# A change to a kernel

A Trainium2 kernel in Tile. Each change is traced through the code before it is run; then its result is given, and at the end why.

## The inputs

The reference program's inputs, by name, type and shape:

~~~text
L0_attn_a_x: float32 [4, 1024, 256]
L0_attn_a_kernel: float32 [3, 16, 256, 64]
L0_attn_a_WO: float32 [1, 1024, 256]
L0_attn_b_w_down_q: float32 [128, 256]
L0_attn_b_w_down_kv: float32 [128, 256]
L0_attn_b_w_up_q: float32 [1024, 128]
L0_attn_b_w_up_k: float32 [1024, 128]
L0_attn_b_w_up_v: float32 [1024, 128]
L0_attn_b_w_out: float32 [256, 1024]
L0_attn_b_ln_scale: float32 [256]
L0_attn_b_ln_bias: float32 [256]
L0_ffn_w1: float32 [256, 1024]
L0_ffn_b1: float32 [1024]
L0_ffn_w2: float32 [1024, 256]
L0_ffn_b2: float32 [256]
~~~

## The kernel

This version passes the check below. Lines that stand in the diff are not repeated here, as marked.

~~~python
from contextlib import ExitStack
import concourse.bass as bass
import concourse.tile as tile
from concourse import mybir
from concourse.bass import ts
from concourse.masks import make_identity
from concourse._compat import with_exitstack
F32 = mybir.dt.float32
AF = mybir.ActivationFunctionType
ALU = mybir.AluOpType
AX = mybir.AxisListType
PSUM = bass.MemoryType.PSUM
P = 128
B, S, D = 4, 1024, 256
H, DH = 16, 64
F = 1024
NC = D // P
NT = S // P
NF = F // P
QB = 512
NQB = S // QB
TQ = QB // P
SQ = 32
NG = P // SQ
HB = 2
# ... lines 26 to 31 stand in the diff
def hybrid_block_kernel(
    ctx: ExitStack,
    tc: tile.TileContext,
    x, wqkv_a, wo_a, wdq, wdkv, wuq, wuk, wuv, wo_b, ln_s, ln_b, w1, b1, w2, b2,
    rope_cos, rope_sin, out,
):
    nc = tc.nc
    ctx.enter_context(tc.manual_schedule())
    const = ctx.enter_context(tc.tile_pool(name="const", bufs=1))
# ... lines 41 to 46 stand in the diff
    for h in range(NQB):
        nc.sync.dma_start(xs[0][:, ts(h, TQ), :], xv[0, :, ts(h, TQ), :])
    ident = const.tile([P, P], F32, name="ident")
    make_identity(nc, ident)
    eps = const.tile([P, 1], F32, name="eps")
    nc.vector.memset(eps, EPS)
# ... lines 53 to 61 stand in the diff
    def scaling(name, blocks, again=False):
        where = {}
        for b, qb in blocks:
            for t in range(TQ):
                where[b, qb * TQ + t] = len(where)
        m = len(where)
        mv = const.tile([P, m, 2], F32, name=f"{name}_mv")
        rstd = const.tile([P, m], F32, name=f"{name}_rstd")
        shift = const.tile([P, m], F32, name=f"{name}_shift")
        more = const.tile([P, m], F32, name=f"{name}_more") if again else None
        def measure(b, t):
            stats = small.tile([P, 6], F32, tag="stats", name="stats")
            nc.vector.bn_stats(stats, xs[b][:, t, :])
            nc.vector.bn_aggr(mv[:, where[b, t], :], stats)
        def finish():
            nc.scalar.activation(rstd, mv[:, :, 1], AF.Sqrt, bias=eps)
            nc.vector.reciprocal(rstd, rstd)
            if again:
                nc.vector.tensor_mul(more, mv[:, :, 1], rstd)
                nc.vector.tensor_mul(more, more, rstd)
                nc.scalar.activation(more, more, AF.Sqrt, bias=eps)
                nc.vector.reciprocal(more, more)
            nc.vector.tensor_mul(shift, mv[:, :, 0], rstd)
            nc.vector.tensor_scalar_mul(shift, shift, -1.0)
        def get(b, t):
            i = slice(where[b, t], where[b, t] + 1)
            return shift[:, i], rstd[:, i], more[:, i] if again else None
        return measure, finish, {k: (lambda k=k: get(*k)) for k in where}
    def standardize(dst, src, shift, rstd):
        nc.scalar.activation(dst, src, AF.Identity, scale=rstd, bias=shift)
    def transposed(dst, src, c, affine=None):
        tr = ps_mm.tile([P, TQ, P], F32, tag="mm", name="tr")
        for t in range(TQ):
            nc.tensor.transpose(tr[:, t, :], src[:, t, ts(c, P)], ident)
        trf = tr.rearrange("p t q -> p (t q)")
        if affine is None:
            nc.scalar.copy(dst[:, c, :], trf)
        else:
            nc.scalar.activation(
                dst[:, c, :], trf, AF.Identity,
                scale=affine[0][:, c : c + 1], bias=affine[1][:, c : c + 1],
            )
    def paired(out, parts, first=True, last=True):
        for i, (lhsT, rhs) in enumerate(parts):
            for j in range(2):
                nc.tensor.matmul(
# ... lines 108 to 130 stand in the diff
            g, qs = steps[s]
            qT, kT = tiles[g]["qT"], tiles[g]["kT"]
            for j in range(2):
                sc[s, j] = ps_sc.tile([P, S], F32, tag="sc", name="sc")
            for m in range(S // 512):
                for j in range(2):
                    rows = slice(j * DH, (j + 1) * DH)
                    nc.tensor.matmul(
                        sc[s, j][:, ts(m, 512)], qT()[rows, ts(qs, P)], kT()[rows, ts(m, 512)],
                        start=True, stop=True,
                    )
        def exponentials(s, j):
            if j == 0:
                probs[s] = pp.tile([P, NK, NG, SQ], F32, tag="p", name="p")
                total[s] = small.tile([P, 2], F32, tag="total", name="total")
            nmax = small.tile([P, 1], F32, tag="nmax", name="nmax")
            nc.vector.tensor_reduce(nmax, sc[s, j], AX.X, ALU.max, negate=True)
            nc.scalar.activation(
                probs[s][:, ts(j, NT)].rearrange("p k c i -> p (k c i)"), sc.pop((s, j)), AF.Exp,
                bias=nmax, accum_out=total[s][:, j : j + 1],
            )
        def invert(s):
            t = total.pop(s)
            nc.vector.reciprocal(t, t)
            nc.scalar.copy(
                probs[s][:, 2 * NT].rearrange("p (j c) i -> p j (c i)", j=2),
                t.unsqueeze(2).to_broadcast([P, 2, DH]),
            )
# ... lines 159 to 172 stand in the diff
            v = tiles[HB * h // NT]["v"]()
            if part == 0:
                av[h] = ps_mm.tile([P, HB * P], F32, tag="mm", name="av")
            half = range(part * NT // 2, (part + 1) * NT // 2)
            paired(
                av[h], [(v[:, k], [pT[h][:, :, :, j * NT + k, :] for j in range(2)]) for k in half],
                first=(part == 0), last=(part == 1),
            )
            if part == 1:
                got = tmp.tile([P, HB * P], F32, tag="sums", name="sums")
                nc.scalar.copy(got, av.pop(h))
                oT[h] = otp.tile([P, HB * P], F32, tag="oT", name="oT")
                nc.gpsimd.tensor_tensor(
                    oT[h].rearrange("p (q a i) -> p a q i", a=NG, i=SQ),
                    got.rearrange("p (a q i) -> p a q i", a=NG, i=SQ),
                    pT.pop(h)[:, :, :, 2 * NT, :],
                    op=ALU.mult,
                )
        def project(h):
            g, t0 = divmod(HB * h, NT)
# ... lines 193 to 357 stand in the diff
                    nc.scalar.mul(dst, pq, scale_a)
                else:
                    nc.scalar.copy(dst, pq)
            def values(m):
                if m == 0:
                    made["v"] = vp.tile([P, NT, P], F32, tag="v", name="v")
                pv = ps_mm.tile([P, 2, P], F32, tag="mm", name="pv")
# ... lines 365 to 414 stand in the diff
            work = []
            for qb in range(NQB):
# ... lines 417 to 436 stand in the diff
                work += [(10 * qb + t, lambda t=t, f=first: f(t)) for t in range(TQ)]
                work += [(10 * qb + t + 2, lambda t=t, f=second: f(t)) for t in range(TQ)]
                work += [(10 * qb + 7 + 2 * c, lambda c=c, f=turned: f(c)) for c in range(NC)]
                work += [(3 * NT + 1 - 2 * i, lambda i=i, f=down: f(i)) for i in range(2)]
# ... lines 441 to 449 stand in the diff
            def rotate(i, qb):
                name, cols = ("qT", "kT")[i], ts(qb, QB)
                if qb == 0:
                    made[name] = qkp.tile([P, S], F32, tag=name, name=name)
                straight, dst = made[i, qb], made[name][:, cols]
                nc.gpsimd.tensor_mul(dst, straight, cos_sb[:, cols])
                nc.gpsimd.tensor_mul(straight, straight, sin_sb[:, cols])
                for r in range(2):
                    nc.gpsimd.dma_start(dst[r::2], straight[1 - r :: 2], accum_op=ALU.add)
            def values(qb):
                if qb == 0:
                    made["v"] = vp.tile([P, NT, P], F32, tag="v", name="v")
# ... lines 462 to 468 stand in the diff
                for qb in range(NQB):
                    k = 3 - 4 * i + 2 * qb
# ... lines 471 to 479 stand in the diff
    inv_freq = 1.0 / base ** (np.arange(0, DH, 2, dtype=np.float32) / DH)
    freqs = np.outer(np.arange(S, dtype=np.float32), inv_freq)
    cos = np.concatenate([np.cos(freqs), np.cos(freqs)], -1)[:, ::2]
    sin = np.concatenate([np.sin(freqs), np.sin(freqs)], -1)[:, ::2]
    cos = np.repeat(cos.T, 2, axis=0)
    sin = np.repeat(sin.T, 2, axis=0)
    sin[1::2] *= -1.0
    return cos.astype(np.float32), sin.astype(np.float32)
def kernel(**inputs):
    import numpy as np
    import concourse.bacc as bacc
    from concourse.bass_utils import run_bass_kernel_spmd
    given = {k: np.asarray(v) for k, v in inputs.items()}
    a, b, f = "L0_attn_a_", "L0_attn_b_", "L0_ffn_"
    cos, sin = _rope_tables()
    laid = {
        "x": given[a + "x"].reshape(B * S, D),
        "wqkv_a": given[a + "kernel"].transpose(0, 2, 1, 3).reshape(3, D, F),
        "wo_a": given[a + "WO"][0].reshape(DH, H, D).transpose(1, 0, 2).reshape(F, D),
        "wdq": given[b + "w_down_q"].T,
        "wdkv": given[b + "w_down_kv"].T,
        "wuq": given[b + "w_up_q"].T,
        "wuk": given[b + "w_up_k"].T,
        "wuv": given[b + "w_up_v"].T,
        "wo_b": given[b + "w_out"].T,
        "ln_s": given[b + "ln_scale"],
        "ln_b": given[b + "ln_bias"],
        "w1": given[f + "w1"],
        "b1": given[f + "b1"],
        "w2": given[f + "w2"],
        "b2": given[f + "b2"],
        "rope_cos": cos,
        "rope_sin": sin,
    }
    nc = bacc.Bacc("TRN2", target_bir_lowering=False, num_devices=1)
    arrays, args = {}, []
    for name, v in laid.items():
        arrays[f"in_{name}"] = v = np.ascontiguousarray(v)
        args.append(
            nc.dram_tensor(f"in_{name}", v.shape, mybir.dt.from_np(v.dtype), kind="ExternalInput").ap()
        )
    args.append(nc.dram_tensor("out_0", (B * S, D), F32, kind="ExternalOutput").ap())
    with tile.TileContext(nc) as tc:
        hybrid_block_kernel(tc, *args)
    r = run_bass_kernel_spmd(nc, [arrays], core_ids=[0])
    return r.results[0]["out_0"].reshape(B, S, D)
~~~

## The check

Each version is built for the chip and then run in the instruction-level simulator with its race detector on. The run must end, and the outputs must be finite and agree with the reference within bounds. A version can fail by a data race, a semaphore race, a deadlock, NaN or inf, wrong values, a read of memory that it has not written, or a refusal by the build. The simulator fills memory that was never written with NaN and refuses most reads of bytes that still belong to an earlier tile. Tile gives a tile its slot at its first write; tiles of one tag take their slots in the order in which the code first writes them, while other ready work may be reordered; a deadlock over slots is found when the kernel is built.

## Change 1, to the kernel above

~~~diff
--- before.py
+++ after.py
@@ -26,6 +26,7 @@
 NHB = NT // HB
 LAG = 4
 NK = 2 * NT + 1
+SENT = NG * HB * NK * SQ
 POOL_DMA = 5
 EPS = 1e-5
 @with_exitstack
@@ -41,6 +42,10 @@
     small = ctx.enter_context(tc.tile_pool(name="small", bufs=6))
     ps_sc = ctx.enter_context(tc.tile_pool(name="ps_sc", bufs=3, space=PSUM))
     ps_mm = ctx.enter_context(tc.tile_pool(name="ps_mm", bufs=2, space=PSUM))
+    pool = lambda name, bufs: ctx.enter_context(tc.tile_pool(name=name, bufs=bufs))
+    pp, tp, ptp, otp, tmp = pool("p", 2), pool("T", 2), pool("pT", 2), pool("oT", 1), pool("tmp", 1)
+    lowp, highp, xnp, rp = pool("low", 2), pool("high", 2), pool("xn", 1), pool("rope", 2)
+    qkp, vp, wp, wop = pool("qk", 2), pool("v", 2), pool("wp", 2), pool("wo", 2)
     xv = x.rearrange("(b t p) d -> b p t d", p=P, t=NT)
     ov = out.rearrange("(b t p) d -> b p t d", p=P, t=NT)
     xs = [const.tile([P, NT, D], F32, tag=f"x{b}", name=f"x{b}") for b in range(B)]
@@ -53,9 +58,23 @@
     b1_sb = const.tile([P, NF], F32, name="b1_sb")
     lns_sb = const.tile([P, NC], F32, name="lns_sb")
     lnb_sb = const.tile([P, NC], F32, name="lnb_sb")
+    w1_sb = const.tile([P, NC, F], F32, name="w1_sb")
+    w2_sb = const.tile([P, NF, D], F32, name="w2_sb")
+    b2_sb = const.tile([P, D], F32, name="b2_sb")
+    wd_sb = const.tile([P, 2, NC, P], F32, name="wd_sb")
+    cos_sb = const.tile([P, S], F32, name="cos_sb")
+    sin_sb = const.tile([P, S], F32, name="sin_sb")
     def load_rest():
         for b in range(1, B):
             nc.sync.dma_start(xs[b], xv[b])
+        nc.gpsimd.dma_start(w1_sb, w1.rearrange("(c p) f -> p c f", p=P))
+        nc.gpsimd.dma_start(w2_sb, w2.rearrange("(c p) d -> p c d", p=P))
+        nc.gpsimd.dma_start(b2_sb, b2.partition_broadcast(P))
+        for i, w in enumerate((wdq, wdkv)):
+            nc.gpsimd.dma_start(wd_sb[:, i], w.rearrange("(c p) r -> p c r", p=P))
+        for j in range(2):
+            nc.gpsimd.dma_start(cos_sb[j * DH : (j + 1) * DH, :], rope_cos)
+            nc.gpsimd.dma_start(sin_sb[j * DH : (j + 1) * DH, :], rope_sin)
         nc.gpsimd.dma_start(b1_sb, b1.rearrange("(c p) -> p c", p=P))
         nc.gpsimd.dma_start(lns_sb, ln_s.rearrange("(c p) -> p c", p=P))
         nc.gpsimd.dma_start(lnb_sb, ln_b.rearrange("(c p) -> p c", p=P))
@@ -108,23 +127,26 @@
                     out[ts(j, DH)], lhsT[:, ts(j, DH)], rhs[j],
                     start=(first and i == 0), stop=(last and i == len(parts) - 1),
                 )
-    def attention(prep_batch, prep_pair, wo_sb, stack, others=()):
-        pool = lambda name, bufs: stack.enter_context(tc.tile_pool(name=name, bufs=bufs))
-        pp, tp, ptp, otp, tmp = pool("p", 2), pool("T", 2), pool("pT", 2), pool("oT", 2), pool("tmp", 1)
+    def attention(prep_batch, prep_pair, wo):
         pairs = [(b, pr) for b in range(B) for pr in range(NF)]
         steps = [(g, qs) for g in range(len(pairs)) for qs in range(NT)]
         n = len(steps)
-        pieces = {}
-        for k, f in others:
-            pieces.setdefault(k, []).append(f)
-        tiles = {}
+        pieces, first = {}, []
+        tiles, wos = {}, {}
+        def load_out(g):
+            wos[g] = wop.tile([P, D], F32, tag="wo", name="wo")
+            nc.gpsimd.dma_start(wos[g], wo[ts(pairs[g][1], P), :])
         for g, (b, pr) in enumerate(pairs):
-            if pr == 0:
-                for k, f in prep_batch(b):
-                    pieces.setdefault(NT * g - 4 * NT + k if g else -2, []).append(f)
-            tiles[g], work = prep_pair(b, pr)
+            for k, f in prep_batch(b) if pr == 0 else ():
+                first.append(f) if g == 0 else pieces.setdefault(NT * g - 4 * NT + k, []).append(f)
+            tiles[g], load, work = prep_pair(b, pr)
+            if g < 2:
+                first.insert(g, load)
+            else:
+                pieces.setdefault(NT * g - NT - 4, []).append(load)
+            pieces.setdefault(NT * g - 1, []).append(lambda g=g: load_out(g))
             for k, f in work:
-                pieces.setdefault(NT * g - NT + k if g else -2, []).append(f)
+                first.append(f) if g == 0 else pieces.setdefault(NT * g - NT + k, []).append(f)
         av = {}
         sc, probs, total, T, pT, oT = {}, {}, {}, {}, {}, {}
         def scores(s):
@@ -159,14 +181,18 @@
         def turn(s):
             h, q = divmod(s, HB)
             if q == 0:
-                T[h] = tp.tile([P, NG, HB, NK, SQ], F32, tag="T", name="T")
+                T[h] = tp.tile([P, SENT], F32, tag="T", name="T").rearrange(
+                    "p (c q k i) -> p c q k i", c=NG, q=HB, k=NK
+                )
             nc.vector.transpose(
                 T[h][:, :, q, :, :].rearrange("p c k i -> p k c i"), probs.pop(s)
             )
         squares = [(a, c) for a in range(NG) for c in range(NG)]
         def send(h, engine, which):
             if h not in pT:
-                pT[h] = ptp.tile([P, NG, HB, NK, SQ], F32, tag="pT", name="pT")
+                pT[h] = ptp.tile([P, SENT], F32, tag="pT", name="pT").rearrange(
+                    "p (a q k i) -> p a q k i", a=NG, q=HB, k=NK
+                )
             for a, c in which:
                 engine.dma_start(pT[h][ts(c, SQ), a], T[h][ts(a, SQ), c])
         def weigh(h, part):
@@ -193,165 +219,184 @@
             b, pr = pairs[g]
             po = ps_mm.tile([P, HB, D], F32, tag="mm", name="po")
             for t in range(HB):
-                paired(po[:, t, :], [(oT[h][:, ts(t, P)], [wo_sb[:, pr, :]] * 2)])
+                paired(po[:, t, :], [(oT[h][:, ts(t, P)], [wos[g]] * 2)])
             oT.pop(h)
             got = tmp.tile([P, HB, D], F32, tag="tmp", name="got")
             nc.scalar.copy(got, po)
             xd = xs[b][:, t0 : t0 + HB, :]
             nc.gpsimd.tensor_add(xd, xd, got)
-        for s in range(-2, n + LAG + 1):
-            h, part = divmod(s - LAG, HB)
-            ahead = 0 <= s + 1 < n
-            if 0 <= s < n:
-                invert(s)
-            if ahead:
-                scores(s + 1)
-                exponentials(s + 1, 0)
-            if part == 0 and 0 <= s // HB - 1 < n // HB:
-                send(s // HB - 1, nc.gpsimd, squares[len(squares) - POOL_DMA :])
-                T.pop(s // HB - 1)
-            if part == 0 and 0 <= h - 1 < n // HB:
-                project(h - 1)
-            if 0 <= h < n // HB:
-                weigh(h, part)
-            if ahead:
-                exponentials(s + 1, 1)
-            if 0 <= s < n:
-                turn(s)
-            if part == 1 and 0 <= s < n:
-                send(s // HB, nc.sync, squares[: len(squares) - POOL_DMA])
-            for f in pieces.get(s, ()):
-                f()
-    def ffn(store, behind=None):
-        with tc.tile_pool(name="fw", bufs=1) as fw, tc.tile_pool(name="fx", bufs=2) as fx, \
-                tc.tile_pool(name="fh", bufs=2) as fh, tc.tile_pool(name="fg", bufs=2) as fg:
-            w1_sb = fw.tile([P, NC, F], F32, name="w1_sb")
-            w2_sb = fw.tile([P, NF, D], F32, name="w2_sb")
-            b2_sb = fw.tile([P, D], F32, name="b2_sb")
-            nc.gpsimd.dma_start(b2_sb, b2.partition_broadcast(P))
-            nc.gpsimd.dma_start(w1_sb, w1.rearrange("(c p) f -> p c f", p=P))
-            nc.gpsimd.dma_start(w2_sb, w2.rearrange("(c p) d -> p c d", p=P))
-            blocks = [(b, qb) for b in range(B) for qb in range(NQB)]
-            factors = {}
-            def measure(which):
-                m = len(which) * TQ
-                stats = fw.tile([P, m, 6], F32, name=f"stats{which[0]}")
-                mv = fw.tile([P, m, 2], F32, name=f"mv{which[0]}")
-                rstd = fw.tile([P, m], F32, name=f"rstd{which[0]}")
-                for i, n in enumerate(which):
-                    b, qb = blocks[n]
+        def steps_with(others):
+            for k, f in others:
+                pieces.setdefault(k, []).append(f)
+            for s in range(-1, n + LAG + 1):
+                h, part = divmod(s - LAG, HB)
+                ahead = 0 <= s + 1 < n
+                if 0 <= s < n:
+                    invert(s)
+                if ahead:
+                    scores(s + 1)
+                    exponentials(s + 1, 0)
+                if part == 0 and 0 <= s // HB - 1 < n // HB:
+                    send(s // HB - 1, nc.gpsimd, squares[len(squares) - POOL_DMA :])
+                    T.pop(s // HB - 1)
+                if part == 0 and 0 <= h - 1 < n // HB:
+                    project(h - 1)
+                if 0 <= h < n // HB:
+                    weigh(h, part)
+                if ahead:
+                    exponentials(s + 1, 1)
+                if 0 <= s < n:
+                    turn(s)
+                if part == 1 and 0 <= s < n:
+                    send(s // HB, nc.sync, squares[: len(squares) - POOL_DMA])
+                for f in pieces.get(s, ()):
+                    f()
+        return first, steps_with
+    blocks = [(b, qb) for b in range(B) for qb in range(NQB)]
+    class Rows:
+        def __init__(self, name, sets, again=False):
+            self.finish, self.get, self.by = [], {}, {}
+            for i, which in enumerate(sets):
+                measure, finish, get = scaling(f"{name}{i}", which, again)
+                self.finish.append(finish)
+                self.get.update(get)
+                self.by.update({k: measure for k in get})
+        def measure(self, n, t):
+            b, t = blocks[n][0], blocks[n][1] * TQ + t
+            self.by[b, t](b, t)
+        def factors(self, n, t):
+            return self.get[blocks[n][0], blocks[n][1] * TQ + t]()
+    def ffn(rows, store):
+        xn, hT, gT, po = {}, {}, {}, {}
+        def normed(n):
+            b, qb = blocks[n]
+            xn[n] = xnp.tile([P, TQ, D], F32, tag="xn", name="xn")
+            for t in range(TQ):
+                xt = xs[b][:, qb * TQ + t, :]
+                standardize(xn[n][:, t, :], xt, *rows.factors(n, t)[:2])
+                nc.gpsimd.tensor_add(xt, xt, b2_sb)
+        def turned(n):
+            hT[n] = lowp.tile([P, NC, QB], F32, tag="low", name="hT")
+            for c in range(NC):
+                transposed(hT[n], xn[n], c)
+        def up(n, f):
+            if f == 0:
+                gT[n] = tp.tile([P, SENT], F32, tag="T", name="gT")[
+                    :, : NF * QB
+                ].rearrange("p (f q) -> p f q", f=NF)
+            ph = ps_sc.tile([P, QB], F32, tag="sc", name="ph")
+            for c in range(NC):
+                nc.tensor.matmul(
+                    ph, w1_sb[:, c, ts(f, P)], hT[n][:, c, :],
+                    start=(c == 0), stop=(c == NC - 1),
+                )
+            nc.scalar.activation(gT[n][:, f, :], ph, AF.Gelu, bias=b1_sb[:, f : f + 1])
+        def down(n, t):
+            b, qb = blocks[n]
+            if t % 2 == 0:
+                po[n] = ps_mm.tile([P, 2, D], F32, tag="mm", name="po")
+            for f in range(NF):
+                nc.tensor.matmul(
+                    po[n][:, t % 2, :], gT[n][:, f, ts(t, P)], w2_sb[:, f, :],
+                    start=(f == 0), stop=(f == NF - 1),
+                )
+            if t % 2:
+                t0 = qb * TQ + t - 1
+                xd = xs[b][:, t0 : t0 + 2, :]
+                nc.vector.tensor_add(xd, xd, po[n])
+                if store:
+                    nc.sync.dma_start(ov[b, :, t0 : t0 + 2, :], xd)
+        return normed, turned, up, down
+    def ffn_between(rows, store, n_steps, nxt=None, prologue=(), ramp=None):
+        normed, turned, up, down = ffn(rows, store)
+        prologue = list(prologue)
+        n = n_steps
+        ends = [(n - 20 + i, lambda i=i: rows.measure(i // TQ, i % TQ)) for i in range(2 * TQ)]
+        ends += [(n - 2, lambda: rows.finish[0]()), (n - 2, lambda: normed(0)), (n - 1, lambda: turned(0))]
+        ends += [(n - 1 + (0, 0, 0, 1, 2, 2, 3, 3)[f], lambda f=f: up(0, f)) for f in range(NF)]
+        ends += [(n, lambda: normed(1))]
+        ends += [(n + 1, lambda m=m, t=t: rows.measure(m, t)) for m in range(2, 6) for t in range(TQ)]
+        ends += [(n + 2, lambda: rows.finish[1]()), (n + 3, lambda: turned(1)), (n + 4, lambda: down(0, 0))]
+        def rest():
+            for t in range(1, TQ):
+                down(0, t)
+            for m in range(1, len(blocks)):
+                for f in range(NF):
+                    up(m, f)
+                    if f == 1 and m + 1 < len(blocks):
+                        normed(m + 1)
+                    if f == 2 and m == 1:
+                        for i in range(2 * TQ):
+                            rows.measure(6 + i // TQ, i % TQ)
+                    if f == 3 and nxt:
+                        for t in range(TQ):
+                            nxt.measure(m - 1, t) if m <= 6 else None
+                    if f == 4 and m == 3:
+                        rows.finish[2]()
+                        if nxt:
+                            nxt.finish[0]()
+                    for _ in range((0, 0, 0, 0, 1, 1, 2, 2)[m]):
+                        if prologue:
+                            prologue.pop(0)()
+                if m + 1 < len(blocks):
+                    turned(m + 1)
                     for t in range(TQ):
-                        nc.vector.bn_stats(stats[:, i * TQ + t, :], xs[b][:, qb * TQ + t, :])
-                        nc.vector.bn_aggr(mv[:, i * TQ + t, :], stats[:, i * TQ + t, :])
-                    factors[n] = mv[:, ts(i, TQ), :], rstd[:, ts(i, TQ)]
-                def finish():
-                    nc.scalar.activation(rstd, mv[:, :, 1], AF.Sqrt, bias=eps)
-                    nc.vector.reciprocal(rstd, rstd)
-                return finish
-            def normed(n):
-                b, qb = blocks[n]
-                xb = xs[b][:, ts(qb, TQ), :]
-                xn = fx.tile([P, TQ, D], F32, tag="xn", name="xn")
-                mv, rstd = factors[n]
+                        down(m, t)
+            while prologue:
+                prologue.pop(0)()
+            if nxt:
+                nxt.finish[1]()
+            else:
                 for t in range(TQ):
-                    nc.vector.tensor_scalar(
-                        xn[:, t, :], xb[:, t, :], mv[:, t, 0:1], rstd[:, t : t + 1],
-                        op0=ALU.subtract, op1=ALU.mult,
-                    )
-                    nc.gpsimd.tensor_add(xb[:, t, :], xb[:, t, :], b2_sb)
-                return xn
-            def turned(xn):
-                hT = fh.tile([P, NC, QB], F32, tag="hT", name="hT")
-                for c in range(NC):
-                    transposed(hT, xn, c)
-                return hT
-            measure([0])()
-            xn = normed(0)
-            second = measure([1])
-            hT = turned(xn)
-            second()
-            rest = None
-            for n, (b, qb) in enumerate(blocks):
-                more = n + 1 < len(blocks)
-                if more:
-                    xn = normed(n + 1)
-                if n == 0:
-                    rest = measure(list(range(2, len(blocks))))
-                gT = fg.tile([P, NF, QB], F32, tag="gT", name="gT")
-                for f in range(NF):
-                    ph = ps_sc.tile([P, QB], F32, tag="sc", name="ph")
-                    for c in range(NC):
-                        nc.tensor.matmul(
-                            ph, w1_sb[:, c, ts(f, P)], hT[:, c, :],
-                            start=(c == 0), stop=(c == NC - 1),
-                        )
-                    nc.scalar.activation(gT[:, f, :], ph, AF.Gelu, bias=b1_sb[:, f : f + 1])
-                if n == 0:
-                    rest()
-                if behind:
-                    behind(n)
-                if more:
-                    hT = turned(xn)
-                for t2 in range(TQ // 2):
-                    po = ps_mm.tile([P, 2, D], F32, tag="mm", name="po")
-                    for t in range(2):
-                        for f in range(NF):
-                            nc.tensor.matmul(
-                                po[:, t, :], gT[:, f, ts(2 * t2 + t, P)], w2_sb[:, f, :],
-                                start=(f == 0), stop=(f == NF - 1),
-                            )
-                    t0 = qb * TQ + 2 * t2
-                    xd = xs[b][:, t0 : t0 + 2, :]
-                    nc.vector.tensor_add(xd, xd, po)
-                    if store:
-                        nc.sync.dma_start(ov[b, :, t0 : t0 + 2, :], xd)
-    with ExitStack() as st:
-        pool = lambda name, bufs: st.enter_context(tc.tile_pool(name=name, bufs=bufs))
-        wa, hp, xp, qkp, vp = pool("wa", 1), pool("ha", 2), pool("xa", 1), pool("qk", 2), pool("v", 2)
-        wqkv_sb = wa.tile([P, 3, NC, F], F32, name="wqkv_sb")
-        wo_sb = wa.tile([P, NF, D], F32, name="wo_sb")
-        for i in (1, 0, 2):
-            nc.gpsimd.dma_start(wqkv_sb[:, i], wqkv_a[i].rearrange("(c p) f -> p c f", p=P))
-        nc.gpsimd.dma_start(wo_sb, wo_a.rearrange("(c p) d -> p c d", p=P))
-        load_rest()
+                    down(len(blocks) - 1, t)
+        last = [(t - 1, lambda t=t: down(len(blocks) - 1, t)) for t in range(TQ)]
+        if nxt:
+            last += [
+                (12 + 2 * i, lambda i=i: nxt.measure(6 + i // TQ, i % TQ)) for i in range(2 * TQ)
+            ] + [(30, lambda: nxt.finish[2]())]
+        return ends, rest, last
+    def layer_a():
         scale_a = 1.0 / (DH * DH * H)
         hTs = {}
-        rows = {}
-        blocks = [(b, qb) for b in range(B) for qb in range(NQB)]
-        for name, which in (("a0", blocks[:1]), ("a1", blocks[1:2]), ("a2", blocks[2:])):
-            measure, finish, got = scaling(name, which)
-            rows.update(got)
-            if name != "a2":
-                for b, qb in which:
-                    for t in range(TQ):
-                        measure(b, qb * TQ + t)
-                finish()
-        later = [(4 + i, lambda k=k: measure(*k)) for i, k in enumerate(got)]
-        later += [(4 + len(got), finish)]
+        rows = Rows("a", (blocks[:1], blocks[1:2], blocks[2:]))
         def batch_a(b):
             work = []
             for qb in range(NQB):
                 k = {}
                 def straight(t, b=b, k=k, qb=qb):
+                    if t == 0 and b == 0:
+                        for i in range(TQ):
+                            rows.measure(qb, i)
+                        rows.finish[qb]()
                     if t == 0:
-                        k["xn"] = xp.tile([P, TQ, D], F32, tag="xn", name="xn")
-                    standardize(k["xn"][:, t, :], xs[b][:, qb * TQ + t, :], *rows[b, qb * TQ + t]()[:2])
+                        k["xn"] = xnp.tile([P, TQ, D], F32, tag="xn", name="xn")
+                    standardize(
+                        k["xn"][:, t, :], xs[b][:, qb * TQ + t, :],
+                        *rows.factors(NQB * b + qb, t)[:2],
+                    )
                 def turned(c, b=b, k=k, qb=qb):
                     if c == 0:
-                        hTs[b, qb] = hp.tile([P, NC, QB], F32, tag=f"hT{qb}", name=f"hT{qb}")
+                        p, tag = ((lowp, "low"), (highp, "high"))[qb]
+                        hTs[b, qb] = p.tile([P, NC, QB], F32, tag=tag, name="hT")
                     transposed(hTs[b, qb], k["xn"], c)
                 work += [(10 * qb + t, lambda t=t, f=straight: f(t)) for t in range(TQ)]
                 work += [(10 * qb + 5 + 2 * c, lambda c=c, f=turned: f(c)) for c in range(NC)]
             return work
         def pair_a(b, pr):
             made = {}
+            def load():
+                w = made["w"] = wp.tile([P, 3, NC, P], F32, tag="w", name="w")
+                for i in (1, 0, 2):
+                    nc.gpsimd.dma_start(
+                        w[:, i], wqkv_a[i, :, ts(pr, P)].rearrange("(c p) f -> p c f", p=P)
+                    )
             def qk(i, qb):
                 name = ("qT", "kT")[i]
                 if qb == 0:
                     made[name] = qkp.tile([P, S], F32, tag=name, name=name)
                 pq = ps_mm.tile([P, QB], F32, tag="mm", name="pq")
                 paired(pq, [
-                    (wqkv_sb[:, i, c, ts(pr, P)], [hTs[b, qb][:, c, :]] * 2) for c in range(NC)
+                    (made["w"][:, i, c, :], [hTs[b, qb][:, c, :]] * 2) for c in range(NC)
                 ])
                 dst = made[name][:, ts(qb, QB)]
                 if i == 0:
@@ -365,50 +410,18 @@
                 for t in range(2):
                     qb, tt = divmod(2 * m + t, TQ)
                     paired(pv[:, t, :], [
-                        (hTs[b, qb][:, c, ts(tt, P)], [wqkv_sb[:, 2, c, ts(pr, P)]] * 2)
+                        (hTs[b, qb][:, c, ts(tt, P)], [made["w"][:, 2, c, :]] * 2)
                         for c in range(NC)
                     ])
                 nc.scalar.copy(made["v"][:, ts(m, 2), :], pv)
             work = [(5 - 4 * i + 2 * qb, lambda i=i, qb=qb: qk(i, qb)) for i in (1, 0) for qb in range(NQB)]
             work += [(5 + 2 * m, lambda m=m: values(m)) for m in range(NT // 2)]
-            return {name: lambda name=name: made[name] for name in ("qT", "kT", "v")}, work
-        attention(batch_a, pair_a, wo_sb, st, later)
-    blocks = [(b, qb) for b in range(B) for qb in range(NQB)]
-    rows_b, finish_b = {}, []
-    measure_b = {}
-    for name, which in (("b0", blocks[:-1]), ("b1", blocks[-1:])):
-        measure, finish, got = scaling(name, which, again=True)
-        rows_b.update(got)
-        finish_b.append(finish)
-        measure_b.update({k: measure for k in got})
-    def behind(n):
-        if n:
-            b, qb = blocks[n - 1]
-            for t in range(TQ):
-                measure_b[b, qb * TQ + t](b, qb * TQ + t)
-        if n == len(blocks) - 1:
-            finish_b[0]()
-    ffn(store=False, behind=behind)
-    for t in range(TQ):
-        measure_b[B - 1, NT - TQ + t](B - 1, NT - TQ + t)
-    finish_b[1]()
-    with ExitStack() as st:
-        pool = lambda name, bufs: st.enter_context(tc.tile_pool(name=name, bufs=bufs))
-        wb, hp, xp, rp = pool("wb", 1), pool("hb", 2), pool("xb", 1), pool("rope", 3)
-        cp, qkp, vp = pool("cb", 1), pool("qk", 2), pool("v", 2)
-        wd_sb = wb.tile([P, 2, NC, P], F32, name="wd_sb")
-        wu_sb = wb.tile([P, 3, F], F32, name="wu_sb")
-        wo_sb = wb.tile([P, NF, D], F32, name="wo_sb")
-        cos_sb = wb.tile([P, S], F32, name="cos_sb")
-        sin_sb = wb.tile([P, S], F32, name="sin_sb")
-        for i, w in enumerate((wdq, wdkv)):
-            nc.sync.dma_start(wd_sb[:, i], w.rearrange("(c p) r -> p c r", p=P))
-        for i, w in enumerate((wuq, wuk, wuv)):
-            nc.sync.dma_start(wu_sb[:, i, :], w)
-        for j in range(2):
-            nc.sync.dma_start(cos_sb[j * DH : (j + 1) * DH, :], rope_cos)
-            nc.sync.dma_start(sin_sb[j * DH : (j + 1) * DH, :], rope_sin)
-        nc.sync.dma_start(wo_sb, wo_b.rearrange("(c p) d -> p c d", p=P))
+            return {name: lambda name=name: made[name] for name in ("qT", "kT", "v")}, load, work
+        later = [(4 + i, lambda i=i: rows.measure(2 + i // TQ, i % TQ)) for i in range(6 * TQ)]
+        later += [(4 + 6 * TQ, lambda: rows.finish[2]())]
+        first, steps = attention(batch_a, pair_a, wo_a)
+        return first, lambda others: steps(later + others)
+    def layer_b(rows):
         scale_b = 1.0 / 8.0
         cs = {}
         def batch_b(b):
@@ -417,20 +430,27 @@
                 k = {}
                 def first(t, b=b, k=k, qb=qb):
                     if t == 0:
-                        k["x1"] = xp.tile([P, TQ, D], F32, tag="x1", name="x1")
+                        if b:
+                            k["x1"] = xnp.tile([P, TQ, D], F32, tag="xn", name="x1")
+                        else:
+                            k["x1"] = ptp.tile([P, SENT], F32, tag="pT", name="x1")[
+                                :, : TQ * D
+                            ].rearrange("p (t d) -> p t d", t=TQ)
                     xt = xs[b][:, qb * TQ + t, :]
-                    standardize(k["x1"][:, t, :], xt, *rows_b[b, qb * TQ + t]()[:2])
+                    standardize(k["x1"][:, t, :], xt, *rows.factors(NQB * b + qb, t)[:2])
                     nc.gpsimd.tensor_add(xt, xt, k["x1"][:, t, :])
                 def second(t, b=b, k=k, qb=qb):
                     x1 = k["x1"][:, t, :]
-                    nc.scalar.mul(x1, x1, rows_b[b, qb * TQ + t]()[2])
+                    nc.scalar.mul(x1, x1, rows.factors(NQB * b + qb, t)[2])
                 def turned(c, k=k):
                     if c == 0:
-                        k["hT"] = hp.tile([P, NC, QB], F32, tag="hT", name="hT")
+                        k["hT"] = lowp.tile([P, NC, QB], F32, tag="low", name="hT")
                     transposed(k["hT"], k["x1"], c, affine=(lns_sb, lnb_sb))
                 def down(i, k=k, qb=qb):
                     if qb == 0:
-                        cs[b, i] = cp.tile([P, S], F32, tag=f"c{i}", name=f"c{i}")
+                        cs[b, i] = highp.tile([P, NC, QB], F32, tag="high", name=f"c{i}").rearrange(
+                            "p c q -> p (c q)"
+                        )
                     pc = ps_mm.tile([P, QB], F32, tag="mm", name="pc")
                     paired(pc, [(wd_sb[:, i, c, :], [k["hT"][:, c, :]] * 2) for c in range(NC)])
                     nc.scalar.copy(cs[b, i][:, ts(qb, QB)], pc)
@@ -441,9 +461,13 @@
             return work
         def pair_b(b, pr):
             made = {}
+            def load():
+                w = made["w"] = wp.tile([P, 3, NC, P], F32, tag="w", name="w")[:, :, 0, :]
+                for i, up in enumerate((wuq, wuk, wuv)):
+                    nc.gpsimd.dma_start(w[:, i], up[:, ts(pr, P)])
             def qk(i, qb):
                 pq = ps_mm.tile([P, QB], F32, tag="mm", name="pq")
-                paired(pq, [(wu_sb[:, i, ts(pr, P)], [cs[b, i][:, ts(qb, QB)]] * 2)])
+                paired(pq, [(made["w"][:, i, :], [cs[b, i][:, ts(qb, QB)]] * 2)])
                 straight = rp.tile([P, QB], F32, tag="straight", name="straight")
                 made[i, qb] = straight
                 nc.scalar.mul(straight, pq, (scale_b, 1.0)[i])
@@ -462,7 +486,7 @@
                 pv = ps_mm.tile([P, TQ, P], F32, tag="mm", name="pv")
                 for t in range(TQ):
                     lhsT = cs[b, 1][:, ts(qb * TQ + t, P)]
-                    paired(pv[:, t, :], [(lhsT, [wu_sb[:, 2, ts(pr, P)]] * 2)])
+                    paired(pv[:, t, :], [(lhsT, [made["w"][:, 2, :]] * 2)])
                 nc.scalar.copy(made["v"][:, ts(qb, TQ), :], pv)
             work = []
             for i in (1, 0):
@@ -471,9 +495,24 @@
                     work += [(k, lambda i=i, qb=qb: qk(i, qb))]
                     work += [(k + 1, lambda i=i, qb=qb: rotate(i, qb))]
             work += [(5 + 2 * qb, lambda qb=qb: values(qb)) for qb in range(NQB)]
-            return {name: lambda name=name: made[name] for name in ("qT", "kT", "v")}, work
-        attention(batch_b, pair_b, wo_sb, st)
-    ffn(store=True)
+            return {name: lambda name=name: made[name] for name in ("qT", "kT", "v")}, load, work
+        return attention(batch_b, pair_b, wo_b)
+    n_steps = B * NF * NT
+    sets = (blocks[:2], blocks[2:6], blocks[6:])
+    first_a, steps_a = layer_a()
+    rows_b = Rows("b", sets, again=True)
+    first_b, steps_b = layer_b(rows_b)
+    end_a, rest_a, ramp_b = ffn_between(Rows("f", sets), False, n_steps, rows_b, first_b)
+    end_b, rest_b, _ = ffn_between(Rows("g", sets), True, n_steps)
+    for f in first_a[:2]:
+        f()
+    load_rest()
+    for f in first_a[2:]:
+        f()
+    steps_a(end_a)
+    rest_a()
+    steps_b(ramp_b + end_b)
+    rest_b()
 def _rope_tables():
     import numpy as np
     base = 10000.0
~~~

### Trace

1. Hunks in order.
   - `SENT = NG * HB * NK * SQ` = 4·2·17·32 = 4352 words.
   - All SBUF pools now open once; `oT` has 1 slot, `xn` 1, `rope` 2 (was 3).
   - w1, w2, b2, wd, cos and sin become const tiles, loaded in `load_rest`.
   - `attention` returns `first` and `steps_with`; weights arrive per pair (tags `w`, `wo`).
   - T and pT become flat tiles with views.
   - Class `Rows` holds the statistics.
   - `ffn` is split into pieces; gT uses tag `T`, hT tag `low`, ph tag `sc`.
   - Layers A and B use `low`, `high`, `xn`; x1 of batch 0 uses tag `pT`.
   - The tail strings the phases together.

2. SBUF space, per partition. Large const tiles: xs 32768, ident 512, w1 8192, w2 8192, b2 1024, wd 2048, cos and sin 8192, giving 60928. Pools: p 17408, T 34816, pT 34816, oT 1024, tmp 1024+2048, low 8192, high 8192, xn 4096, rope 4096, qk 16384, v 8192, wp 6144, wo 2048, giving 148480. Together 209408.
   Small tiles, padded to 32 bytes: eps, b1, lns, lnb 128; `small` 6·3·32 = 576; statistics a 576, b 640, f 512, g 512. The total is 212352. The Trainium skill's SBUF page gives about 208 KiB usable. It fits by about 500 bytes, so space is tight but not exceeded by what is printed.

3. PSUM. `sc` is 3 slots of 4096 bytes (6 banks) and `mm` is 2 banks: 8 in all. ph is 2048 bytes, within an `sc` slot. Each matmul output is at most 512 fp32.

4. Tag `T` at the end of layer A, with n = 256. T[h] is first written at s=2h and last read by the Pool send at s=2h+2. gT[0] is first written by `up(0, 0)` at s=255, after `turn` and the sync send of that step. T[126] was last read at s=254, so it has a slot to inherit. T[127] is read at s=256; gT[1] comes in `rest`. gT[m] follows `down(m-2)`. This order holds.

5. Tag `T` at the start of layer B. gT[7] is read by `down(7, t)` at s=-1..2, in `pieces`. T[0] at s=0 takes gT[6]'s slot, free since `rest`. T[1] is first written by `turn(2)`, before `down(7, 3)` in the same step. Is this a cycle?
   Step 2 runs `send(0, nc.gpsimd, ...)` before `turn(2)`, so T[0] has no later reader and its slot can serve. Should T[1] wait for gT[7] instead, `down(7, 3)` runs on TensorE: its po tile began at s=1, and the VectorE work that the scores and exponentials ahead of it need precedes `turn(2)`. Nothing feeding that matmul waits for `turn(2)`, so there is no cycle.

6. Tag `pT`. x1 of batch 0 takes two slots in the prologue, after the last `weigh` of layer A at s=n+3 and its sends. Only `[:, : TQ * D]` is used, and `standardize` fills each t before `second` and `transposed` read it. pT[0] starts at s=1 of layer B, after the x1 tiles are finished.

7. Tag `low` (2 slots) during the prologue. `first_b` has 2 loads + 24 batch pieces + 10 pair pieces = 36. Trips m=4, 5, 6 pop 8, 8, 16; m=7 takes 4. At m=5 the first b tile is written at f=2 and takes hT[4], read out in m=4; `down` reads it by f=5. By hT[6] at the end of m=5 both it and hT[5], finished by `up(5, 7)`, are read out. At m=6 the second b tile takes the slot that hT[6] does not hold. By hT[7] at the end of m=6 both are read out. No overlap. In later batches, writes fall at offsets 7 and 17 and reads at 23 and 25: two live tiles, two slots.

8. Tag `high` holds both c tiles, and the second batch writes c1 first (offset 23, s=8g-9), then c0 (8g-7). Would the changed order hurt? The last pair of the previous batch reads c0 at 8(g-1)-8+5 = 8g-11 and c1 in `values(1)` at 8g-9. That `values` piece is appended before the new batch's pieces, so it runs first. c0's slot is free for the new c1, and c1's for the new c0.

9. Tags with one slot. xn: turned at offsets 5..7 (A) or 7..9 (B) precedes the next block at 10; `normed(1)` at n follows `turned(0)` at n-1; `normed(m+1)` follows `turned(m)`. oT: written at s=2h+5, read by `project(h)` at 2h+6, rewritten at 2h+7. rope: written at k, consumed at k+1, next at k+2; two slots suffice.

10. Weights. `load(g)` runs at 8g-12; earliest use is 8g-9 (B) or 8g-7 (A). The w slot of g-2 was last read at 8(g-2)+3 or earlier. `insert(g, load)` puts both first loads ahead of the pieces. `load_out(g)` at 8g-1 precedes the first project at 8g+6; wo of g ends at 8g+12, before wo of g+2 at 8g+15. Shapes agree: `w[:, i]` is [P, NC, P] in A and [P, P] in B, and `[wos[g]] * 2` supplies [P, D].

11. Statistics. A: blocks 0 and 1 are measured inside `straight`, blocks 2..7 at s=4..27, finish at 28, first needed at 32. f: blocks 0, 1 at n-20..n-13, finish n-2 before `normed(0)`; blocks 2..5 at n+1, finish n+2; 6, 7 at m=1, after the last `project` at n+4, finish at m=3, before `normed(6)`. b: `nxt.measure(m - 1, t)` follows `down(m-1)`; finish[0] at m=3 precedes the prologue at m=4; finish[1] closes `rest`, ahead of batch 1 at s=32; blocks 6, 7 at 12..26 follow `down(7)`, finish 30, needed at 160. Every factor is written first, and x has its intended stage when measured.

12. Start and PSUM `mm`. The loop now begins at -1 instead of -2; the smallest key is -1 (pair 1 in B, `load_out(0)`, `down(7, 0)`), so no piece is lost. `down(7, 0)` holds one mm tile from s=-1 to 0, and the next pair's pq at s=1 uses the other; av begins at s=4. At n-1 and n+3, `turned` follows the closing half of `weigh`. No slot cycle appears.

13. Neighbours and legality. The added Pool work touches SBUF only, and PSUM is read by ScalarE and VectorE. Residual updates and x reads are the same tiles, so dependency tracking orders them. The removed nested pools carried address-reuse waits, which are no longer needed because tags now carry the reuse.

14. Forecast: a pass. The riskiest access is T[1] over the slots of T[0] and gT[7], closed by `send(s // HB - 1, nc.gpsimd, ...)` preceding `turn(s)`. The remaining doubts are the margin of about 500 bytes (a build refusal) and a slot cycle.

Verdict before the run: it passes the check (chance of passing: 77 in 100).

### Result

The version passed the check. It also gave the right result on a Trainium2 chip.

## Why change 1 passed

A near version deadlocked:

~~~text
DeadlockException: Deadlock detected!
Tile x1_13708 (needed by I-13709, InstActivation from kernel.py::109) is waiting for a slot of tag 'xn' of pool 'xn' (bufs=1); all of that tag's slots are held by xn_13691.
Tile ph_13741 (needed by I-13742, InstMatmult from kernel.py::286) is waiting for a slot of tag 'sc' of pool 'ps_sc' (bufs=3); all of that tag's slots are held by ph_13711, ph_13729, ph_13735.
If the tiles on a line above must be live at the same time, raise bufs= for their tag or give some of them another tag.
  line 552, in kernel: with tile.TileContext(nc) as tc:
~~~

From that version to this one:

~~~diff
--- before.py
+++ after.py
@@ -27,4 +27,5 @@
 LAG = 4
 NK = 2 * NT + 1
+SENT = NG * HB * NK * SQ
 POOL_DMA = 5
 EPS = 1e-5
@@ -181,5 +182,5 @@
             h, q = divmod(s, HB)
             if q == 0:
-                T[h] = tp.tile([P, NG * HB * NK * SQ], F32, tag="T", name="T").rearrange(
+                T[h] = tp.tile([P, SENT], F32, tag="T", name="T").rearrange(
                     "p (c q k i) -> p c q k i", c=NG, q=HB, k=NK
                 )
@@ -190,5 +191,7 @@
         def send(h, engine, which):
             if h not in pT:
-                pT[h] = ptp.tile([P, NG, HB, NK, SQ], F32, tag="pT", name="pT")
+                pT[h] = ptp.tile([P, SENT], F32, tag="pT", name="pT").rearrange(
+                    "p (a q k i) -> p a q k i", a=NG, q=HB, k=NK
+                )
             for a, c in which:
                 engine.dma_start(pT[h][ts(c, SQ), a], T[h][ts(a, SQ), c])
@@ -279,5 +282,5 @@
         def up(n, f):
             if f == 0:
-                gT[n] = tp.tile([P, NG * HB * NK * SQ], F32, tag="T", name="gT")[
+                gT[n] = tp.tile([P, SENT], F32, tag="T", name="gT")[
                     :, : NF * QB
                 ].rearrange("p (f q) -> p f q", f=NF)
@@ -333,6 +336,7 @@
                         if nxt:
                             nxt.finish[0]()
-                    if m >= 4 and prologue:
-                        prologue.pop(0)()
+                    for _ in range((0, 0, 0, 0, 1, 1, 2, 2)[m]):
+                        if prologue:
+                            prologue.pop(0)()
                 if m + 1 < len(blocks):
                     turned(m + 1)
@@ -427,5 +431,10 @@
                 def first(t, b=b, k=k, qb=qb):
                     if t == 0:
-                        k["x1"] = xnp.tile([P, TQ, D], F32, tag="xn", name="x1")
+                        if b:
+                            k["x1"] = xnp.tile([P, TQ, D], F32, tag="xn", name="x1")
+                        else:
+                            k["x1"] = ptp.tile([P, SENT], F32, tag="pT", name="x1")[
+                                :, : TQ * D
+                            ].rearrange("p (t d) -> p t d", t=TQ)
                     xt = xs[b][:, qb * TQ + t, :]
                     standardize(k["x1"][:, t, :], xt, *rows.factors(NQB * b + qb, t)[:2])
~~~

The riskiest place is the layer-B prologue run inside `rest()`. Tag `xn` has one slot. At `f == 1` of trip m, `normed(m + 1)` fills it, and the readers come only in `turned(m + 1)`, after all eight `up(m, f)`.

The near version also gave batch 0's `x1` that tag. Its pops start at m=4: f=0 and f=1 pop the two loads, and f=2 pops `first(0)`. So `x1` would be written while xn of block 5 still awaits `turned(5)`. That write is the waiting InstActivation, behind which the later Gelus stand on ScalarE. The ph tiles therefore stay unread. The three held ones are likely f=3, 4 and 5, and the matmul into the next ph waits for a slot. The transposes that would release `xn` come behind that matmul on TensorE. The message's two lines close this cycle.

The passing version takes `x1` for `b == 0` from `ptp.tile([P, SENT], F32, tag="pT", name="x1")`. Both `pT` slots are idle between layer A's last `weigh(127, 1)` at s=259 and layer B's first `send` at s=1. Later batches keep `xn`, with no FFN `normed` between their writes and reads. The rule is from code and message: with the slot of a single-slot tag held, it must not be requested ahead of its own release when that release stands, on in-order queues, behind instructions that wait for work queued behind the request on the requester's engine.

The trace in hindsight. Step 6 decided it: it places batch 0's `x1` in `pT` and shows both slots idle. It does not say that `xn` would deadlock, and step 9 tests `xn` only against its own users. Step 14 ranked T[1] as riskiest, whereas the near version broke at `x1`.

The recount gives 212352 bytes of SBUF, about 500 below the limit; 36 prologue entries, popped 8, 8, 16 and 4; and the keys of steps 8 to 11 as stated. Step 12's mm account leaves out the pq of pair 1 at s=-1, which its own key list implies.

The pass settles the doubt about the margin and the doubt about a slot cycle. Steps 7, 9 and 10 use offsets that the printed lines support.

To carry over. When work of the next phase is threaded into a loop, check for each single-slot tag it borrows whether the slot's current reader is issued later, behind instructions that wait on the borrower's own engine.
